# A change to a kernel

A Trainium2 kernel in raw Bass. Each change is traced through the code before it is run; then its result is given, and at the end why.

## The inputs

From the reference program:

~~~python
kernel_name = 'mk_gps_d1_gnn_r8_05a2e4'
~~~

The reference program's inputs, by name, type and shape:

~~~text
x: float32 [6250, 256]
src: int32 [106250]
dst: int32 [106250]
L0_gnn_W1: float32 [256, 256]
L0_gnn_b1: float32 [256]
L0_gnn_W2: float32 [256, 256]
L0_gnn_b2: float32 [256]
L0_gnn_a: float32 [1]
L0_mix_Wqkv: float32 [1536, 256]
L0_mix_Wout: float32 [256, 512]
L0_mix_bout: float32 [256]
L0_ffn_gamma: float32 [256]
L0_ffn_beta: float32 [256]
L0_ffn_Wr: float32 [256, 8]
L0_ffn_br: float32 [8]
L0_ffn_W1: float32 [8, 256, 512]
L0_ffn_b1: float32 [8, 512]
L0_ffn_W2: float32 [8, 512, 256]
L0_ffn_b2: float32 [8, 256]
~~~

## The kernel

This version passes the check below. Parts that the changes do not touch are left out, as marked.

~~~python
import concourse.bass as bass
from concourse import mybir
from contextlib import ExitStack
P = 128
class Chain:
    def __init__(self, engine, semaphore):
        self.engine, self.semaphore, self.count, self.step = engine, semaphore, 0, None
    def __call__(self, instruction):
        self.mark(instruction)
        self.wait()
    def mark(self, instruction):
        instruction.then_inc(self.semaphore, 1)
        self.count += 1
    def wait(self, but=0):
        self.engine.wait_ge(self.semaphore, self.count - but if self.step is None else self.step + (self.count - but))
    def enter(self, i, per_turn):
        self.step, self.per_turn, self.at_entry = i * per_turn, per_turn, self.count
    def leave(self, turns):
        assert self.count - self.at_entry == self.per_turn, (self.count - self.at_entry, self.per_turn)
        self.count, self.step = self.at_entry + self.per_turn * turns, None
def gps_layer(nc, x, src, dst, gnn_w1, gnn_b1, gnn_w2, gnn_b2, gnn_a, wqkv, wout, bout,
              gamma, beta, wr, br, ffn_w1, ffn_b1, ffn_w2, ffn_b2, out):
    f32, i32, f16 = mybir.dt.float32, mybir.dt.int32, mybir.dt.float16
# ... lines 24 to 26 left out
    ds = bass.ds
    N, F = x.shape
    E = src.shape[0]
    KT = F // P
    NB = -(-N // P)
    LAST = N - (NB - 1) * P
    COLS, REST = E // P, E % P
    U = 16
    EC = -(-(COLS + 1) // U) * U
    NC = -(-((E + NB * (P - 1)) // P) // U) * U
    HC = NC // 2
    NW = -(-NC // P)
    TURNS, SORT_TURNS = NC // U, EC // U
    SC_TURNS = 12
    SW = 64
    SC_FROM = 2 * SC_TURNS
    HE = EC // 2
# ... lines 44 to 47 left out
    IB = 4
    FC = F + 1
    RING = 16
    def width(p):
        return FC if p < 2 else F
    def banked(p):
        return 4 if p < 2 else 8
    def group(p):
        return 2 if p < 2 else 4
    SG = 4
    LEAD = 8
    OH = 8
# ... lines 60 to 68 left out
    NE, D, H = ffn_w1.shape
    HT = H // P
    G = 4
    FOLD = 16
    ER = 4
# ... lines 74 to 79 stand in the diff
    ctx = ExitStack()
    with ctx:
        def sb(name, shape, dt):
            return ctx.enter_context(nc.sbuf_tensor(name, shape, dt))
        def sem(name):
            return ctx.enter_context(nc.semaphore(name))
        def dram(name, shape, dt=f32):
            return nc.dram_tensor(name, shape, dt).ap()
        ctx.enter_context(nc.allow_non_contiguous_dma("the last column of edges"))
        PS = ctx.enter_context(nc.psum_tensor("PS", [P, 8, 512], f32))
        tables = [dram(f"table{p}", (NB * P, F)) for p in range(4)]
        blk_dram = [dram(f"blk_dram{o}", (P, NW), i32) for o in range(2)]
# ... lines 92 to 99 left out
        scattered_d = dram("scattered_d", (P * NC, 1), i32)
        skip_d = dram("skip_d", (NB * P, F))
        accs = [sb(f"acc{n}", [P, NB, FC], f32) for n in range(2)]
        REGION = 13000
        region = sb("region", [P, REGION], f32)
        gbuf = sb("gbuf", [P, U, FC], f32)
        ohg = sb("ohg", [P, U, P], f32)
# ... lines 107 to 113 stand in the diff
        iota_1 = sb("iota_1", [P, P], f16)
        iota_w = sb("iota_w", [P, NW], f32)
        lower = sb("lower", [P, P], f32)
        ones = sb("ones", [P, P], f32)
        ident = sb("ident", [P, P], f32)
        cen = sb("cen", [P, P], f32)
        z16 = sb("z16", [P, P], f16)
        inv = sb("inv", [P, 2, NB], f32)
        vecs = sb("vecs", [P, 3, F], f32)
        a_col = sb("a_col", [P, 1], f32)
        gmat = sb("gmat", [P, KT, F], f32)
        def carve(base, sizes):
            views, at = {}, 0
            for name, (shape, dt) in sizes.items():
# ... lines 128 to 132 left out
                if dt is not f32:
# ... lines 134 to 140 left out
            assert at <= base.shape[1], (at, base.shape)
            return views
        acc_flat = [a[:, :, :].rearrange("p b f -> p (b f)") for a in accs]
        gbuf_flat = gbuf[:, :, :].rearrange("p b f -> p (b f)")
        ohg_flat = ohg[:, :, :].rearrange("p b f -> p (b f)")
        ge = carve(ohg_flat, {"ge": ((NW, NB), f32)})["ge"]
        scattered = ohg_flat[:, NW * NB:NW * NB + NC].bitcast(i32)
        r = carve(region, {
            "edges": ((2, EC), i32), "key16": ((EC,), f16), "pos": ((EC,), f32), "chunk0": ((EC,), f32),
            "slot0": ((EC,), f32), "fa0": ((EC,), f32), "fb0": ((EC,), f32)})
        ring1 = carve(region, {"ohc": ((RING, NC), f16), "ohs": ((RING, P), f16), "ti": ((2, EC), i32),
                               "ohv": ((2 * RING, P), f16), "unp": ((NC,), i32)})
        at_ohv = RING * (NC + P) // 2 + 2 * EC
        r["row_of"] = region[:, at_ohv:at_ohv + NB * P // 2].bitcast(f16).rearrange("p (b n) -> p b n", n=P)
        for name in ("ti", "ohv", "unp"):
            r[name] = ring1[name]
        EL = EC + LEAD
        r1 = carve(acc_flat[1], {"chunk1": ((EL,), f32), "slot1": ((EL,), f32), "fa1": ((EL,), f32),
                                 "fb1": ((EL,), f32)})
        ring0 = carve(acc_flat[1][:, 4 * EL:], {"ohc": ((RING, NC), f16), "ohs": ((RING, P), f16)})
        ohc, ohs = [ring0["ohc"], ring1["ohc"]], [ring0["ohs"], ring1["ohs"]]
        r.update(r1)
        edges, key16, pos, ti, row_of = (r[k] for k in ("edges", "key16", "pos", "ti", "row_of"))
        chunk_of = [r["chunk0"], r["chunk1"]]
        slot_of = [r["slot0"], r["slot1"]]
        field_a = [r["fa0"], r["fa1"]]
        field_b = [r["fb0"], r["fb1"]]
        ohv = r["ohv"].rearrange("p (k f) n -> p k f n", f=2)
        small = sb("small", [P, 8, SW], f32)
        nch, endc, first, mean_c, rstd_c, var_c, tmp_c = (small[:, k, :] for k in range(7))
        nega = small[:, 7, 0:1]
        stats7, mv7 = sb("stats7", [P, R7, 6], f32), sb("mv7", [P, R7, 2], f32)
        nch_i = sb("nch_i", [P, 2], i32)
        bw = sb("bw", [P, NW], f32)
        bw_i = sb("bw_i", [P, NW], i32)
        x_sb = acc_flat[1][:, 0:NB * F].rearrange("p (b f) -> p b f", f=F)
# ... lines 177 to 183 stand in the diff
            ln[k] for k in ("behind", "spread", "blocks_before", "blocks_upto", "nch_b"))
        mx = carve(region, {
            "wkv": ((KT, 2 * INNER), f32), "wq": ((PAIRS, F), f32), "woutT": ((PAIRS, F), f32),
# ... lines 187 to 192 left out
        fr = carve(region, {"w1": ((NE, KT, H), f32), "b2r": ((NE, F), f32), "w2g": ((KT, F), f32),
                            "gb": ((2, KT), f32), "wr": ((KT, NE), f32), "br": ((NE,), f32),
                            "skip": ((G, F), f32), "resid": ((G, F), f32)})
        fa_ = carve(acc_flat[0], {"w2": ((NE, HT, F), f32), "b1r": ((NE, H), f32), "shift": ((KT, P), f32)})
# ... lines 197 to 201 left out
        fs = sb("fs", [P, 800], f32)
        sm = carve(fs, {"inv": ((G,), f32), "stats": ((G, 6), f32), "mv": ((G, 2), f32), "rstd": ((5, G), f32), "nega": ((1,), f32),
                        "lg": ((G, NE), f32), "top": ((G, 8), f32), "topi": ((G, 8), u32),
                        "tv": ((2, NB), f32), "key": ((2, NB), f32), "pad": ((1,), f32),
                        "tok": ((NCE + ER,), i32), "dest": ((NCE,), i32), "wgt": ((NCE,), f32),
                        "eid": ((NCE + ER,), i32), "tokb": ((ER,), i32), "destb": ((ER,), i32)})
        fb_ = carve(ohg_flat, {"pos": ((NK,), f32), "run": ((NK,), f32), "oh": ((NK,), f32), "chunk": ((NK,), f32),
                               "slot": ((NK,), f32), "ti": ((2, NK), i32), "val": ((NK,), f32), "w": ((4, NB), f32),
                               "wt": ((2, NB), f32), "cnt": ((NE,), f32), "nch": ((NE,), f32), "nchi": ((2, NE), i32),
                               "endc": ((NE,), f32), "base": ((NE,), f32)})
        fc = carve(gbuf_flat, {"ohs": ((CE7, P), f32), "ohc": ((CE7, NCE), f32), "ohv": ((CE7, 2, NCE), f32)})
        fd = carve(gbuf_flat, {"iw": ((NCE + ER,), f32), "ge": ((NCE + ER, NE), f32), "ew": ((NCE + ER,), f32),
                               "dummy": ((NCE,), f32), "none": ((NCE,), f32), "a": ((NCE,), f32)})
        fe = carve(gbuf_flat, {"xg": ((ER, F), f32), "h": ((2, H), f32), "hT": ((2, H), f32), "y": ((ER, F), f32)})
        xT = carve(ohg_flat, {"xT": ((2, F), f32)})["xT"]
        yl = [gbuf_flat[:, n * 2 * G * F:(n + 1) * 2 * G * F].rearrange("p (b j f) -> p b j f", b=G, j=2) for n in range(2)]
        s_pad, s_const, s_raw = sem("s_pad"), sem("s_const"), sem("s_raw")
        s_edges, s_x, s_w, s_vec = sem("s_edges"), sem("s_x"), sem("s_w"), sem("s_vec")
        s_dve, s_pool = sem("s_dve"), sem("s_pool")
        s_bw = [sem(f"s_bw{o}") for o in range(2)]
        s_mask, s_hist, s_nch, s_first, s_carry, s_rank, s_put = [
            sem(n) for n in ("s_mask", "s_hist", "s_nch", "s_first", "s_carry", "s_rank", "s_put")]
        s_bwd, s_bwr = [[sem(f"{n}{o}") for o in range(2)] for n in ("s_bwd", "s_bwr")]
        s_oh, s_ohs, s_sorted, s_idx = [[sem(f"{n}{o}") for o in range(2)] for n in ("s_oh", "s_ohs", "s_sorted", "s_idx")]
        s_used = sem("s_used")
# ... lines 227 to 235 stand in the diff
        s_hz, s_hr = sem("s_hz"), sem("s_hr")
        s_wkv, s_wkvc, s_xtl, s_kv, s_sq, s_var, s_sdv, s_kn, s_dots = [
            sem(n) for n in ("s_wkv", "s_wkvc", "s_xtl", "s_kv", "s_sq", "s_var", "s_sdv", "s_kn", "s_dots")]
        s_dz, s_dcp, s_pp, s_ppc, s_gm, s_gmc = [sem(n) for n in ("s_dz", "s_dcp", "s_pp", "s_ppc", "s_gm", "s_gmc")]
        s_sl, s_mix, s_res, s_st = [sem(n) for n in ("s_sl", "s_mix", "s_res", "s_st")]
        s_wd, s_wl, s_settled = [sem(n) for n in ("s_wd", "s_wl", "s_settled")]
        s_fw = sem("s_fw")
        (s_gt, s_gtc, s_u, s_z, s_v1, s_d1, s_fold, s_shift, s_xf, s_xfd, s_xfree, s_xft, s_xftc, s_lg, s_lgc,
         s_ei, s_ed, s_ex, s_ecnt, s_etot, s_eoh, s_eohv, s_eused, s_eopen, s_esort, s_iw, s_ready,
         s_it, s_t1e, s_c1, s_up, s_b1, s_ge, s_t2, s_c2, s_dn, s_b2, s_scl, s_yfreed, s_add, s_od) = [sem(n) for n in (
# ... lines 246 to 248 left out
        s_fl = [sem(f"s_fl{n}") for n in range(2)]
        s_ys = [sem(f"s_ys{k}") for k in range(ER)]
# ... lines 251 to 257 stand in the diff
            j = k % banked(p)
            return PS[:, 4 + j, 0:FC] if p < 2 else PS[:, 4 + j // 2, (j % 2) * F:(j % 2 + 1) * F]
        def rows(d, b, n=1):
            return d[ds(b * P, n * P), :].rearrange("(b p) f -> p b f", p=P)
        def by_group(engine, first, second, third, link=None, links=0):
# ... lines 263 to 265 left out
            with engine.Fori(0, (NG - 2) // 2) as i:
                if link is not None:
                    link.enter(i, links)
# ... lines 269 to 272 left out
            if link is not None:
                link.leave((NG - 2) // 2)
# ... lines 275 to 280 left out
        def settle(engine):
            engine.sem_inc(s_settled, 1)
        block = ctx.enter_context(nc.Block())
        @block.sync
        def _(sp):
            sp.wait_ge(s_pad, 2)
            for n, e in enumerate((dst, src)):
                sp.dma_start(edges[:, n, 0:COLS], e[0:COLS * P].rearrange("(p c) -> p c", p=P)).then_inc(s_edges, 16)
# ... lines 289 to 292 left out
            sp.dma_start(ln["w1"], gnn_w1.rearrange("(k p) f -> p k f", p=P)).then_inc(s_w, 16)
# ... lines 294 to 305 left out
            sp.dma_start(scattered_d.rearrange("(p c) a -> p (c a)", c=NC), scattered).then_inc(s_emptied, 16)
            sp.wait_ge(s_wkvc, 2)
            sp.dma_start(wkv_d, ln["wkv"]).then_inc(s_wd, 16)
            sp.dma_start(wout_d, ln["woutT"]).then_inc(s_wd, 16)
            for b in range(NB + 2):
                if b < NB:
                    sp.wait_ge(s_xn, b + 1)
                    sp.dma_start(xn_d[b * P:(b + 1) * P, :], ln["xn"][:, b % R7, :]).then_inc(s_lnd[PART_OF[b % R7]], 16)
                if b >= 2:
                    sp.wait_ge(s_t1c, b - 1)
                    sp.dma_start(tables[0][(b - 2) * P:(b - 1) * P, :], ln["t1"][:, (b - 2) % R7, :]).then_inc(s_lnd[PART_OF[(b - 2) % R7]], 16)
                if b < NB:
                    sp.wait_ge(s_xtc, b + 1)
                    sp.dma_start(xt_d[b * P:(b + 1) * P, :], ln["xt"][:, b % R7, :]).then_inc(s_lnd[PART_OF[b % R7]], 16)
            chunk_blocks(1)
            for h in range(2):
                sp.wait_ge(s_sc[h], SC_TURNS * U * 16)
            sp.dma_start(scattered, scattered_d.rearrange("(p c) a -> p (c a)", c=NC)).then_inc(s_scattered, 16)
            def store_table(p):
                for n in range(NR7):
                    sp.wait_ge(s_fin, p * NR7 + n + 1)
                    sp.dma_start(rows(tables[p + 1], n * R7, R7), accs[p % 2][:, n * R7:(n + 1) * R7, 0:F]).then_inc(s_tab, 16)
            sp.wait_ge(s_idx[1], 1)
            sp.wait_ge(s_ohs[1], EC + LEAD)
            sp.wait_ge(s_wd, 32)
            sp.dma_start(mx["wkv"].rearrange("p a b -> p (a b)"), wkv_d).then_inc(s_wl, 16)
            sp.dma_start(mx["woutT"].rearrange("p a b -> p (a b)"), wout_d).then_inc(s_wl, 16)
            sp.dma_start(mx["wq"], wqkv[0:INNER, :].rearrange("(q p) c -> p q c", p=P)).then_inc(s_wl, 16)
            store_table(0)
            with sp.Fori(0, NB) as i:
                sp.wait_ge(s_kv, i + 1)
                settle(sp)
# ... lines 338 to 340 left out
            with sp.Fori(0, NB) as i:
# ... lines 342 to 345 left out
                settle(sp)
# ... lines 347 to 349 left out
                settle(sp)
# ... lines 351 to 353 left out
            sp.dma_start(fr["b2r"], ffn_b2.rearrange("(a e) f -> a e f", a=1).broadcast_to([P, NE, F])).then_inc(s_fw, 16)
# ... lines 355 to 357 left out
            sp.dma_start(fr["br"], br.unsqueeze(0).broadcast_to([P, NE])).then_inc(s_fw, 16)
            sp.wait_ge(s_tab, 48 * NR7)
            sp.dma_start(fa_["w2"], ffn_w2.rearrange("e (t p) f -> p e t f", p=P)).then_inc(s_fw, 16)
            sp.dma_start(fa_["b1r"], ffn_b1.rearrange("(a e) f -> a e f", a=1).broadcast_to([P, NE, H])).then_inc(s_fw, 16)
# ... lines 362 to 376 left out
            sp.sem_inc(s_yfreed, ER)
# ... lines 378 to 381 left out
            for k in range(ER):
                sp.wait_ge(s_g[k], XG0 + 16 * (NCE // ER + 1))
# ... lines 384 to 391 left out
        def _(pool):
            link = Chain(pool, s_pool)
            gp = nc.gpsimd
            gp.memset(edges, NB * P).then_inc(s_pad, 1)
            gp.memset(x_sb[:, NB - 1, :], 0.0).then_inc(s_pad, 1)
            gp.memset(scattered, 0).then_inc(s_empty, 1)
# ... lines 398 to 401 left out
            iota(iota_1[:, :], P, 1, 0).then_inc(s_const, 1)
            iota(iota_c[:, :], NC, 0, 0).then_inc(s_const, 1)
            iota(iota_w[:, :], NW, 0, NW).then_inc(s_const, 1)
            gp.memset(ones[:, :], 1.0).then_inc(s_const, 1)
            gp.memset(z16[:, :], 0.0).then_inc(s_const, 1)
# ... lines 407 to 412 left out
            link(gp.memset(behind[:, :], -1.0))
            gp.affine_select(out=behind[:, :], in_=behind[:, :], compare_op=ALU.is_ge, fill=0.0, base=0,
                             pattern=[[-1, P]], channel_multiplier=1).then_inc(s_const, 1)
            link(gp.memset(spread[:, :], 0.0))
            link(gp.memset(spread[:, NB - 1:NB], 1.0))
            gp.memset(spread[:, NB - 1 + HALF:NB + HALF], 1.0).then_inc(s_const, 1)
            link(gp.memset(blocks_before[:, 0:HALF], 1.0))
            link(gp.memset(blocks_before[:, HALF:P], 0.0))
            gp.affine_select(out=blocks_before[:, 0:HALF], in_=blocks_before[:, 0:HALF], compare_op=ALU.is_gt, fill=0.0, base=0,
                             pattern=[[1, HALF]], channel_multiplier=-1).then_inc(s_const, 1)
            link(gp.memset(blocks_upto[:, :], 1.0))
            gp.affine_select(out=blocks_upto[:, :], in_=blocks_upto[:, :], compare_op=ALU.is_ge, fill=0.0, base=0,
                             pattern=[[1, SW]], channel_multiplier=-1).then_inc(s_const, 1)
            link(gp.memset(row_of[:, :, :], 0.0))
            link(gp.affine_select(out=row_of[:, :, :], in_=row_of[:, :, :], compare_op=ALU.not_equal, fill=float(P), base=0,
                                  pattern=[[-1, NB], [0, P]], channel_multiplier=1))
            gp.affine_select(out=row_of[:, :, :], in_=row_of[:, :, :], compare_op=ALU.not_equal, fill=1.0, base=-HALF,
                             pattern=[[-1, NB], [0, P]], channel_multiplier=1).then_inc(s_const, 1)
            pool.wait_ge(s_const, 13)
            link(gp.tensor_copy(cen[:, :], ident[:, :]))
            for h in range(P // DH):
                q = cen[h * DH:(h + 1) * DH, h * DH:(h + 1) * DH]
                link(gp.tensor_scalar(q, q, -1.0 / DH, None, ALU.add))
            link(gp.memset(sm["pad"], 0.0))
            gp.affine_select(out=sm["pad"], in_=sm["pad"], compare_op=ALU.is_gt, fill=float(NE), base=LAST,
                             pattern=[[0, 1]], channel_multiplier=-1).then_inc(s_const, 1)
# ... lines 439 to 471 stand in the diff
                pool.wait_ge(s_lnd[n], NR7 * PART[n] * 48)
            pool.wait_ge(s_wd, 32)
# ... lines 474 to 476 left out
            pool.wait_ge(s_idx[1], 1)
# ... lines 478 to 487 left out
            gp.iota(fb_["val"], pattern=[[1, 2], [2 * P, NB]], base=1, channel_multiplier=2,
                    allow_small_or_imprecise_dtypes=True).then_inc(s_ei, 1)
            with pool.Fori(0, NK // CE7) as i:
                pool.wait_ge(s_eoh, i + 1)
                for f, v in enumerate((fb_["val"], fb_["wt"].rearrange("p j b -> p (j b)"))):
                    if f == 0:
                        gp.tensor_tensor(fc["ohv"][:, :, 0, :], fc["ohc"], v[:, ds(i * CE7, CE7)].unsqueeze(2).broadcast_to([P, CE7, NCE]), ALU.mult).then_inc(s_eohv, 1)
            pool.wait_ge(s_esort, 1)
            gp.iota(fd["iw"], pattern=[[1, NCE + ER]], base=0, channel_multiplier=0, allow_small_or_imprecise_dtypes=True).then_inc(s_iw, 1)
            gp.iota(fd["dummy"], pattern=[[P, NCE]], base=2 * NB * P + 1, channel_multiplier=1, allow_small_or_imprecise_dtypes=True).then_inc(s_iw, 1)
            def gather(k, count):
                pool.wait_ge(s_it, count)
                settle(pool)
                gp.indirect_dma_start(fe["xg"][:, k, :], None, xf_d, bass.IndirectOffsetOnAxis(sm["tokb"][:, k:k + 1], 0)).then_inc(s_g[k], 16)
# ... lines 502 to 505 left out
            with pool.Fori(0, NCE // ER) as i:
                for k in range(ER):
                    gather(k, i * ER + (ER + k + 1))
                    pool.wait_ge(s_scl, i * ER + (k + 1))
                    settle(pool)
                    gp.indirect_dma_start(ye_d, bass.IndirectOffsetOnAxis(sm["destb"][:, k:k + 1], 0), fe["y"][:, k, :], None).then_inc(s_ys[k], 16)
        @block.scalar
        def _(act):
# ... lines 514 to 517 left out
            A(ln["wkv"], PS[:, 0:4, :].rearrange("p a b -> p (a b)"), ACT.Copy).then_inc(s_wkvc, 1)
            A(ln["woutT"], PS[:, 4:6, :].rearrange("p a b -> p (a b)"), ACT.Copy).then_inc(s_wkvc, 1)
# ... lines 520 to 522 left out
            def normalized(b):
# ... lines 524 to 526 left out
                A(ln["xn"][:, b % R7, :], x_sb[:, b, :], ACT.Identity,
                  bias=mean_c[:, b:b + 1], scale=rstd_c[:, b:b + 1]).then_inc(s_xn, 1)
            normalized(0)
            for b in range(NB + 2):
                if b + 1 < NB:
                    normalized(b + 1)
                act.wait_ge(s_rank, NB + b + 1)
                if b >= 2:
                    A(ln["t1"][:, (b - 2) % R7, :], PS[:, 6 + b % 2, 0:F], ACT.Copy).then_inc(s_t1c, 1)
                if b < NB:
                    A(ln["xt"][:, b % R7, :], PS[:, 4 + b % 2, 0:F], ACT.Copy).then_inc(s_xtc, 1)
            def sort_column(o, i, k):
                c = i * U + k
# ... lines 540 to 569 stand in the diff
                    act.wait_ge(s_kv, i + 2)
                    A(mx["sq"].rearrange("p h d -> p (h d)"), PS[:, 0:2, :].rearrange("p a b -> p (a b)"), ACT.Square).then_inc(s_sq, 1)
# ... lines 572 to 579 stand in the diff
                    act.wait_ge(s_fin, NR7 + n - 1)
                a = accs[1][:, n * R7:(n + 1) * R7, 0:F]
                A(negative[n % 2], a, ACT.Relu, scale=-1.0)
# ... lines 583 to 588 left out
                    m = A(mx["dots"][s, q, s], PS[s, 2, q * P + h * DH:q * P + (h + 1) * DH], ACT.Copy)
            m.then_inc(s_dcp, 1)
            act.wait_ge(s_pp, 1)
# ... lines 592 to 611 stand in the diff
            def act_second(q, par, n):
                low = xh[par][:, 0:n, :]
                act.wait_ge(s_z, q + 1)
                act.wait_ge(s_xfree, q + 1)
                settle(act)
# ... lines 617 to 620 left out
                settle(act)
# ... lines 622 to 641 left out
            with act.Fori(0, NCE // ER) as i:
                for k in range(ER):
                    act.wait_ge(s_t2, i * ER + (k + 1))
# ... lines 645 to 647 left out
                    act.wait_ge(s_b2, i * ER + (k + 3))
                    A(fe["y"][:, k, :], fe["y"][:, k, :], ACT.Copy, scale=sm["wgt"][:, ds(i * ER + k, 1)]).then_inc(s_scl, 1)
# ... lines 650 to 657 left out
        def _(dve):
# ... lines 659 to 677 left out
            def block_mask(b):
                TS(ln["mask"][:, b % MR, :], key16, float(b), None, ALU.is_equal).then_inc(s_mask, 1)
            def histogram(o):
                for b in range(NB):
                    if b >= MR:
                        dve.wait_ge(s_hist, o * NH + (b - MR) // 2 + 1)
                    block_mask(b)
            def carries(o):
                dve.wait_ge(s_hist, (o + 1) * NH)
# ... lines 687 to 699 left out
                TS(ln["carry"], ti[:, 1, :], first[:, 0:1], None, ALU.add).then_inc(s_carry, 1)
            def put(o, b):
                dve.wait_ge(s_rank, o * NB + b + 1)
                if b:
                    dve.wait_ge(s_put, o * NB + b)
                settle(dve)
                V.copy_predicated(pos.rearrange("p (h c) -> p h c", h=2),
                                  ln["mask"][:, b % MR, :].bitcast(u16).rearrange("p (h c) -> p h c", h=2),
                                  PS[:, 2 * (b % 2):2 * (b % 2) + 2, 0:HE]).then_inc(s_put, 1)
# ... lines 709 to 722 left out
            def fields(o):
                key, other = edges[:, o, :], edges[:, 1 - o, :]
# ... lines 725 to 727 left out
                link(V.tensor_copy(chunk_of[o][:, 0:EC], ti[:, 1, :]))
                link(TS(ti[:, 1, :], ti[:, 0, :], P - 1, None, ALU.bitwise_and))
                link(V.tensor_copy(slot_of[o][:, 0:EC], ti[:, 1, :]))
                link(TS(ti[:, 0, :], other, 2, None, ALU.logical_shift_right))
                link(V.tensor_copy(field_a[o][:, 0:EC], ti[:, 0, :]))
                link(TS(ti[:, 0, :], other, 3, 8, ALU.bitwise_and, ALU.logical_shift_left))
                link(TS(ti[:, 1, :], key, P - 1, None, ALU.bitwise_and))
                if o:
                    for v in (chunk_of[o], slot_of[o], field_a[o], field_b[o]):
                        m = V.memset(v[:, EC:EL], 0.0)
                    link(m)
                link(STT(out=field_b[o][:, 0:EC], in0=ti[:, 1, :], scalar=1.0, in1=ti[:, 0, :], op0=ALU.add, op1=ALU.add))
            dve.wait_ge(s_edges, 64)
            dve.wait_ge(s_const, N_CONST)
            keys(0)
            histogram(0)
# ... lines 744 to 746 left out
            c = slice(0, SC_FROM * U)
            link(STT(out=ln["place"], in0=slot_of[0][:, c], scalar=float(NC), in1=chunk_of[0][:, c], op0=ALU.mult, op1=ALU.add))
            STT(out=ln["edge"], in0=field_a[0][:, c], scalar=1024.0, in1=field_b[0][:, c], op0=ALU.mult, op1=ALU.add).then_inc(s_places, 1)
            chunk_numbers(0)
            dve.wait_ge(s_x, 32)
            with dve.Fori(0, NR7) as i:
                link.enter(i, 3)
# ... lines 754 to 756 left out
                settle(dve)
# ... lines 758 to 760 left out
                link(V.tensor_copy(ln["mv"][:, ds(i * R7, R7), :], mv7[:, :, :]))
            link.leave(NR7)
            TS(var_c[:, 0:NB], ln["mv"][:, :, 1], EPS, None, ALU.add).then_inc(s_stat, 1)
# ... lines 764 to 767 left out
            STT(out=mean_c[:, 0:NB], in0=ln["mv"][:, :, 0], scalar=-1.0, in1=rstd_c[:, 0:NB], op0=ALU.mult, op1=ALU.mult).then_inc(s_ln, 1)
            def sort_column(o, i, k):
                c = i * U + k
                if o == 0 and k % SG == 0:
                    dve.wait_ge(s_used, (i - SC_FROM) * (U // SG) + (k // SG + 1))
                TS(ohc[o][:, k % RING, :], iota_c[:, :], chunk_of[o][:, ds(c, 1)], None, ALU.is_equal)
                TS(ohs[o][:, k % RING, :], iota_h[:, :], slot_of[o][:, ds(c, 1)], None, ALU.is_equal).then_inc(s_oh[o], 1)
            def unpack(o):
                dve.wait_ge(s_sorted[o], 1)
                a, b = ti.rearrange("p a b -> p (a b)")[:, 0:NC], r["unp"]
                link(V.tensor_copy(a.rearrange("p (h c) -> p h c", h=2), PS[:, 0:2, 0:HC]))
                link(V.tensor_copy(b.rearrange("p (h c) -> p h c", h=2), PS[:, 2:4, 0:HC]))
                if o == 0:
                    dve.wait_ge(s_scattered, 16)
                    t = idx[o][:, 0:NC]
# ... lines 783 to 786 left out
                link(TS(idx[o][:, 0:NC], b, 255, None, ALU.bitwise_and))
                link(V.tensor_copy(dl[o][:, 0:NC], idx[o][:, 0:NC]))
                V.memset(idx[o][:, NC:NC + U], 0)
                link(V.memset(dl[o][:, NC:NC + U], 0.0))
                link(TS(a, a, 2, None, ALU.logical_shift_left))
                link(TS(b, b, 8, None, ALU.logical_shift_right))
                TT(idx[o][:, 0:NC], a, b, ALU.bitwise_or).then_inc(s_idx[o], 1)
# ... lines 794 to 797 left out
            dve.wait_ge(s_xn, NB)
            dve.wait_ge(s_xpad, 16)
# ... lines 800 to 806 stand in the diff
            def block_numbers(p, i):
                return nc.values_load_multi_w_load_instructions(
                    blk_row[p % 2][0:1, ds(i * U, U)], engines=(DVE,), min_val=0, max_val=NB - 1,
                    skip_runtime_bounds_check_because="computed on the chip as a minimum with NB - 1")[1]
            def add_chunk(p, i, k, block_of):
                if k % group(p) == 0:
                    dve.wait_ge(s_mm[p], i * (U // group(p)) + (k // group(p) + 1))
                dve.wait_ge(s_acc[p], i * U + (U + k))
                a = accs[p % 2][:, ds(block_of[k], 1), 0:width(p)].rearrange("p a f -> p (a f)")
                TT(a, a, chunk_sum(p, k), ALU.add).then_inc(s_acc[p], 1)
            def one_hots(p, i, h):
# ... lines 818 to 835 stand in the diff
                            body(i, k)
                        if p:
                            one_hot(p, i, k + OH)
                        elif k == 1:
                            one_hots(p, i, 1)
# ... lines 841 to 848 stand in the diff
                    link(TS(inv[:, p, :], accs[p][:, :, F], 1.0, None, ALU.max))
                    link(V.reciprocal(inv[:, p, :], inv[:, p, :]))
# ... lines 851 to 858 left out
            dve.wait_ge(s_bwr[0], 16)
            dve.wait_ge(s_bwr[1], 16)
            dve.wait_ge(s_zero, 2)
            for c in range(LEAD):
                sort_column(1, 0, c)
            acc_pass(0, 0, SORT_TURNS, lambda i, k: sort_column(1, i, k + LEAD))
            acc_pass(0, SORT_TURNS, TURNS)
            unpack(1)
            finish_mean(0)
            def kv_body(i, k):
                ss = [mx["ss"][:, n, :] for n in range(4)]
# ... lines 870 to 878 left out
                if k == 15:
                    link.wait()
                    TT(mx["kv"], PS[:, 0:2, :].rearrange("p a (h d) -> p (a h) d", d=DH),
# ... lines 882 to 888 stand in the diff
            dve.wait_ge(s_dots, 1)
            link(TS(nega, a_col[:, 0:1], -1.0, None, ALU.mult))
# ... lines 891 to 903 left out
            def res_body(i, k):
                if k == 8:
                    dve.wait_ge(s_mix, i + 2)
                    dve.wait_ge(s_sl, i * 48 + 48)
                    link(TT(mx["rs"], mx["xb"], PS[:, 0, 0:F], ALU.add))
# ... lines 909 to 915 stand in the diff
            def fold_beta(i, k):
                if k == 8:
                    dve.wait_ge(s_fold, i - FOLD + 2)
                    b = fa_["b1r"][:, ds(i - FOLD, 1), :].rearrange("p a h -> p (a h)")
                    TT(b, b, PS[:, 0, :], ALU.add).then_inc(s_shift, 1)
            acc_pass(3, 0, FOLD)
# ... lines 922 to 927 left out
            TT(fr["br"], fr["br"], PS[:, 1, 0:NE], ALU.add).then_inc(s_shift, 1)
            acc_pass(3, FOLD, FOLD + NE, fold_beta)
            acc_pass(3, FOLD + NE, TURNS)
            dve.wait_ge(s_acc[3], NC + U)
# ... lines 932 to 1015 left out
            with dve.Fori(0, NK // CE7) as i:
# ... lines 1017 to 1020 left out
                TT(fc["ohc"], iota_c[:, 0:NCE].unsqueeze(1).broadcast_to([P, CE7, NCE]), wide(fb_["chunk"], NCE), ALU.is_equal).then_inc(s_eoh, 1)
# ... lines 1022 to 1038 left out
            TS(sm["eid"], fd["ew"], float(NE - 1), None, ALU.min).then_inc(s_ready, 1)
# ... lines 1040 to 1055 left out
            with dve.Fori(0, NCE // ER) as i:
                es = experts_of(i)
                for k in range(ER):
                    w_ = i * ER + k
                    dve.wait_ge(s_t1e, w_ + 1)
                    token_numbers(k, w_ + ER)
# ... lines 1062 to 1073 left out
        def _(pe):
            MM, TR = nc.tensor.matmul, nc.tensor.transpose
            pe.wait_ge(s_const, N_CONST)
            def signal(semaphore):
                pe.drain().then_inc(semaphore, 1)
            def histogram(o):
                for b in range(NB):
                    pe.wait_ge(s_mask, 2 * o * NB + b + 1)
                    for h in range(2):
# ... lines 1083 to 1089 stand in the diff
                MM(PS[:, 3, 0:NB], nch_b[:, :], blocks_upto[:, 0:NB], start=True, stop=True)
                signal(s_first)
                pe.wait_ge(s_carry, o + 1)
            def rank(o, b):
                pe.wait_ge(s_mask, (2 * o + 1) * NB + b + 1)
                if b >= 2:
                    pe.wait_ge(s_put, o * NB + b - 1)
# ... lines 1097 to 1108 stand in the diff
                for q in range(2 * PAIRS):
                    MM(PS[:, kt * 2 + q // PAIRS, (q % PAIRS) * P:(q % PAIRS + 1) * P],
                       raw["wkv"][:, q, kt * P:(kt + 1) * P], cen[:, :], start=True, stop=True)
# ... lines 1112 to 1115 left out
            signal(s_wkv)
# ... lines 1117 to 1120 left out
            for b in range(NB + 2):
                if b < NB:
                    pe.wait_ge(s_xn, b + 1)
# ... lines 1124 to 1130 stand in the diff
                        MM(PS[:, 6 + (b - 1) % 2, 0:F], ln["xt"][:, (b - 1) % R7, kt * P:(kt + 1) * P],
                           ln["w1"][:, kt, :], start=kt == 0, stop=kt == KT - 1)
            def open_sort(o):
                for f in range(2):
                    for h in range(2):
                        MM(PS[:, 2 * f + h, 0:HC], z16[:, :], iota_c[:, 0:HC], start=True, stop=False)
                if o == 0:
                    pe.sem_inc(s_used, RING // SG)
            def sort_column(o, i, k):
                pe.wait_ge(s_ohs[o], (i - sort_from[o]) * U + (k + 1))
                for f in range(2):
                    for h in range(2):
# ... lines 1143 to 1149 stand in the diff
                        MM(PS[:, 2 * f + h, 0:HC], z16[:, :], iota_c[:, 0:HC], start=False, stop=True)
# ... lines 1151 to 1180 stand in the diff
            close_sort(1)
            product_pass(0, SORT_TURNS, TURNS)
            def dots():
                kv = mx["kv"].rearrange("p h d -> p (h d)")
                for q in range(PAIRS):
                    MM(PS[:, 2, q * P:(q + 1) * P], kv[:, INNER + q * P:INNER + (q + 1) * P],
                       kv[:, q * P:(q + 1) * P], start=False, stop=False, skip_group_check=True)
            def kv_body(i, k):
                if k in (3, 5):
# ... lines 1190 to 1193 left out
                    for kt in range(KT):
                        MM(PS[:, h, :], mx["xt"][:, kt, :], mx["wkv"][:, kt, h * INNER:(h + 1) * INNER],
                           start=kt == 0, stop=kt == KT - 1)
                    if h == 1:
                        signal(s_kv)
                if k == 9:
                    dots()
            pe.wait_ge(s_idx[1], 1)
            pe.wait_ge(s_wl, 48)
            pe.sem_inc(s_kv, 1)
            MM(PS[:, 2, :], z16[:, :], iota_c[:, 0:512], start=True, stop=False, skip_group_check=True)
            product_pass(1, 0, NB, kv_body)
# ... lines 1206 to 1233 left out
            def fold_body(i, k):
                if k == 4:
                    pe.wait_ge(s_shift, i - FOLD + 3)
# ... lines 1237 to 1295 left out
            MM(PS[:, 0, 64:64 + NE], ones[:, :], fb_["cnt"], start=True, stop=True).then_inc(s_etot, 1)
# ... lines 1297 to 1306 left out
            MM(PS[:, 0, 0:2 * NCE], z16[:, :], iota_c[:, 0:2 * NCE], start=False, stop=True).then_inc(s_esort, 1)
# ... lines 1308 to 1311 left out
            def turn_x(k, count):
                pe.wait_ge(s_g[k % ER], XG0 + count)
# ... lines 1314 to 1360 left out
~~~

## The check

Each version is built for the chip and then run in the instruction-level simulator with its race detector on. The run must end, and the outputs must be finite and agree with the reference within bounds. A version can fail by a data race, a semaphore race, a deadlock, NaN or inf, wrong values, a read of memory that it has not written, or a refusal by the build. The simulator fills memory that was never written with NaN and refuses most reads of bytes that still belong to an earlier tile.

## Change 1, to the kernel above

~~~diff
--- before.py
+++ after.py
@@ -74,6 +74,7 @@
     NCE = -(-((2 * N + NE * (P - 1)) // P) // ER) * ER
     CE7 = 7
     NG = NB // G
+    assert U // IB == ER and OH % IB == 0
     assert NB % R7 == 0 and NB == NG * G + 1 and NG % 2 == 0 and SORT_TURNS % 2 == 0 and HC <= 512
     assert NB < SORT_TURNS and NB < TURNS and SC_FROM * U <= COLS
     assert NB < HALF and HE <= 512 and NC <= 2048
@@ -107,7 +108,6 @@
         idx = [sb(f"idx{o}", [P, NC + U], i32) for o in range(2)]
         dl = [sb(f"dl{o}", [P, NC + U], f16) for o in range(2)]
         blk_row = [sb(f"blk_row{o}", [1, P * NW], i32) for o in range(2)]
-        idxb = sb("idxb", [P, U], i32)
         iota_c = sb("iota_c", [P, NC], f16)
         iota_f = sb("iota_f", [P, P], f32)
         iota_h = sb("iota_h", [P, P], f16)
@@ -177,7 +177,7 @@
         ln = carve(acc_flat[0], {
             "xn": ((R7, F), f32), "xt": ((R7, F), f32), "t1": ((R7, F), f32), "mv": ((NB, 2), f32),
             "w1": ((KT, F), f32), "wkv": ((KT * 2 * INNER,), f32), "woutT": ((PAIRS * F,), f32),
-            "place": ((SC_FROM * U,), i32), "edge": ((SC_FROM * U,), i32), "places": ((2, U), i32), "edges": ((2, U), i32),
+            "place": ((SC_FROM * U,), i32), "edge": ((SC_FROM * U,), i32),
             "mask": ((MR, EC), f16), "carry": ((EC,), f16), "behind": ((P,), f16), "spread": ((NB - 1 + P,), f16),
             "blocks_before": ((P,), f16), "blocks_upto": ((SW,), f16), "nch_b": ((P,), f16)})
         behind, spread, blocks_before, blocks_upto, nch_b = (
@@ -227,9 +227,8 @@
         s_stat, s_sd, s_ln, s_xn, s_xtc, s_t1c, s_xpad = [
             sem(n) for n in ("s_stat", "s_sd", "s_ln", "s_xn", "s_xtc", "s_t1c", "s_xpad")]
         s_lnd = [sem(f"s_lnd{n}") for n in range(3)]
-        s_g = [sem(f"s_g{k}") for k in range(U)]
-        s_idxb, s_ohg, s_mm, s_acc = [
-            [sem(f"{n}_{p}") for p in range(4)] for n in ("s_idxb", "s_ohg", "s_mm", "s_acc")]
+        s_g = [sem(f"s_g{k}") for k in range(U // IB)]
+        s_ohg, s_mm, s_acc = [[sem(f"{n}_{p}") for p in range(4)] for n in ("s_ohg", "s_mm", "s_acc")]
         s_zero, s_fin, s_tab = sem("s_zero"), sem("s_fin"), sem("s_tab")
         s_empty, s_emptied, s_places, s_scattered = [sem(n) for n in ("s_empty", "s_emptied", "s_places", "s_scattered")]
         s_sc = [sem(f"s_sc{h}") for h in range(2)]
@@ -251,7 +250,7 @@
         s_yl = [sem(f"s_yl{k}") for k in range(2)]
         sort_from = (SC_FROM, 0)
         N_CONST = 14
-        XG0 = 4 * TURNS * 16
+        XG0 = 4 * TURNS * IB * 16
         N_VEC = 4 * 16
         N_FW = 9 * 16
         def chunk_sum(p, k):
@@ -439,33 +438,24 @@
             def memset_acc(p):
                 gp.memset(accs[p % 2][:, :, :], 0.0).then_inc(s_zero, 1)
             def gather_pass(p):
-                with pool.Fori(0, TURNS) as i:
-                    for k in range(U):
-                        if k % IB == 0:
-                            pool.wait_ge(s_idxb[p], i * (U // IB) + (k // IB + 1))
-                            pool.wait_ge(s_acc[p], i * U + (k + IB))
-                            settle(pool)
-                        gp.indirect_dma_start(gbuf[:, k, 0:F], None, tables[p],
-                                              bass.IndirectOffsetOnAxis(idxb[:, k:k + 1], 0)).then_inc(s_g[k], 16)
-            def scatter(h, c):
-                link(gp.tensor_copy(ln["places"][:, h, :], ln["place"][:, ds(c, U)]))
-                link(gp.tensor_copy(ln["edges"][:, h, :], ln["edge"][:, ds(c, U)]))
-                settle(pool)
-                for k in range(U):
-                    gp.indirect_dma_start(scattered_d, bass.IndirectOffsetOnAxis(ln["places"][:, h, k:k + 1], 0),
-                                          ln["edges"][:, h, k:k + 1], None).then_inc(s_sc[h], 16)
+                pool.wait_ge(s_idx[p % 2], 1)
+                for c in range(NC):
+                    pool.wait_ge(s_acc[p], c + 1)
+                    gp.indirect_dma_start(gbuf[:, c % U, 0:F], None, tables[p],
+                                          bass.IndirectOffsetOnAxis(idx[p % 2][:, c:c + 1], 0)).then_inc(s_g[c % U // IB], 16)
+            def scatter(i, h):
+                if i:
+                    pool.wait_ge(s_sc[h], i * (U * 16))
+                for c in range((2 * i + h) * U, (2 * i + h + 1) * U):
+                    gp.indirect_dma_start(scattered_d, bass.IndirectOffsetOnAxis(ln["place"][:, c:c + 1], 0),
+                                          ln["edge"][:, c:c + 1], None).then_inc(s_sc[h], 16)
             pool.wait_ge(s_wkvc, 2)
             gp.memset(gbuf[:, :, F:FC], 1.0).then_inc(s_zero, 1)
             pool.wait_ge(s_emptied, 16)
             pool.wait_ge(s_places, 1)
-            for h in range(2):
-                scatter(h, h * U)
-            with pool.Fori(1, SC_TURNS) as i:
-                link.enter(i - 1, 4)
+            for i in range(SC_TURNS):
                 for h in range(2):
-                    pool.wait_ge(s_sc[h], i * (U * 16))
-                    scatter(h, i * 2 * U + h * U)
-            link.leave(SC_TURNS - 1)
+                    scatter(i, h)
             for h in range(2):
                 pool.wait_ge(s_sc[h], SC_TURNS * U * 16)
             for n in range(3):
@@ -540,30 +530,17 @@
                 act.wait_ge(s_oh[o], (i - sort_from[o]) * U + (k + 1))
                 A(ohv[:, k % RING, 0, :], ohs[o][:, k % RING, :], ACT.Copy, scale=field_a[o][:, ds(c, 1)])
                 A(ohv[:, k % RING, 1, :], ohs[o][:, k % RING, :], ACT.Copy, scale=field_b[o][:, ds(c, 1)]).then_inc(s_ohs[o], 1)
-            with act.Fori(SC_FROM, SORT_TURNS) as i:
+            for i in range(SC_FROM, SORT_TURNS):
                 for k in range(U):
                     sort_column(0, i, k)
-            def row_numbers(p, i, h):
-                act.wait_ge(s_acc[p], i * U + (IB * h + IB))
-                nc.scalar.copy(idxb[:, IB * h:IB * h + IB], idx[p % 2][:, ds(i * U + IB * h, IB)]).then_inc(s_idxb[p], 1)
-            def idx_pass(p, start, end, body=None):
-                if start == 0:
-                    if p:
-                        act.wait_ge(s_idxb[p - 1], (U // IB) * TURNS + 1)
-                    row_numbers(p, 0, 0)
-                with act.Fori(start, end) as i:
+            def turns(start, end, body):
+                for i in range(start, end):
                     for k in range(U):
-                        if k < U // IB - 1:
-                            row_numbers(p, i, k + 1)
-                        if k == IB:
-                            row_numbers(p, i + 1, 0)
-                        if body is not None:
-                            body(i, k)
+                        body(i, k)
             act.wait_ge(s_idx[0], 1)
             for c in range(LEAD):
                 sort_column(1, 0, c)
-            idx_pass(0, 0, SORT_TURNS, lambda i, k: sort_column(1, i, k + LEAD))
-            idx_pass(0, SORT_TURNS, TURNS)
+            turns(0, SORT_TURNS, lambda i, k: sort_column(1, i, k + LEAD))
             act.wait_ge(s_fin, NR7)
             def with_kv(i, k):
                 if k == 7:
@@ -572,8 +549,7 @@
                 if k == 10:
                     act.wait_ge(s_var, i + 1)
                     A(mx["ss"][:, 1, :], mx["ss"][:, 0, :], ACT.Sqrt).then_inc(s_sdv, 1)
-            idx_pass(1, 0, NB, with_kv)
-            idx_pass(1, NB, TURNS)
+            turns(0, NB, with_kv)
             for n in range(NR7):
                 act.wait_ge(s_hz, n + 1)
                 if n >= 2:
@@ -592,20 +568,16 @@
             A(mx["pp"].rearrange("p a b -> p (a b)"), PS[:, 0:2, :].rearrange("p a b -> p (a b)"), ACT.Copy).then_inc(s_ppc, 1)
             act.wait_ge(s_gm, 1)
             A(gmat[:, :, :].rearrange("p a b -> p (a b)"), PS[:, 3, :], ACT.Copy, scale=1.0 / N).then_inc(s_gmc, 1)
-            idx_pass(2, 0, TURNS)
             def fold_gamma(i, k):
                 if k == 12:
                     act.wait_ge(s_fold, i - FOLD + 2)
-                    settle(act)
                     for kt in range(KT):
                         w = fr["w1"][:, ds(i - FOLD, 1), kt, :].rearrange("p a h -> p (a h)")
                         A(w, w, ACT.Copy, scale=fr["gb"][:, 0, kt:kt + 1])
-            idx_pass(3, 0, FOLD)
             act.wait_ge(s_fold, 1)
             for kt in range(KT):
                 A(fr["wr"][:, kt, :], fr["wr"][:, kt, :], ACT.Copy, scale=fr["gb"][:, 0, kt:kt + 1])
-            idx_pass(3, FOLD, FOLD + NE, fold_gamma)
-            idx_pass(3, FOLD + NE, TURNS)
+            turns(FOLD, FOLD + NE, fold_gamma)
             def act_first(q, par, n):
                 act.wait_ge(s_gt, q + 1)
                 A(fg["gT"][:, :, 0:n * P], PS[:, 0:2, 0:n * P], ACT.Copy).then_inc(s_gtc, 1)
@@ -800,7 +772,7 @@
             fields(1)
             dve.wait_ge(s_bwd[0], 16)
             chunk_numbers(1)
-            with dve.Fori(SC_FROM, SORT_TURNS) as i:
+            for i in range(SC_FROM, SORT_TURNS):
                 for k in range(U):
                     sort_column(0, i, k)
             unpack(0)
@@ -818,18 +790,18 @@
                 TT(ohg[:, 8 * h:8 * h + 8, :], iota_1[:, :].unsqueeze(1).broadcast_to([P, 8, P]),
                    dl[p % 2][:, ds(i * U + 8 * h, 8)].unsqueeze(2).broadcast_to([P, 8, P]), ALU.is_equal).then_inc(s_ohg[p], 1)
             def one_hot(p, i, k):
-                TS(ohg[:, k % U, :], iota_1[:, :], dl[p % 2][:, ds(i * U + k, 1)], None, ALU.is_equal).then_inc(s_ohg[p], 1)
-            def acc_pass(p, start, end, body=None, links=0):
+                m = TS(ohg[:, k % U, :], iota_1[:, :], dl[p % 2][:, i * U + k:i * U + k + 1], None, ALU.is_equal)
+                if k % IB == IB - 1:
+                    m.then_inc(s_ohg[p], 1)
+            def acc_pass(p, start, end, body=None):
                 if start == 0:
                     if p == 0:
                         one_hots(p, 0, 0)
                     else:
-                        dve.wait_ge(s_ohg[p - 1], 2 * TURNS + 1 if p == 1 else NC + OH)
+                        dve.wait_ge(s_ohg[p - 1], 2 * TURNS + 1 if p == 1 else (NC + OH) // IB)
                         for k in range(OH):
                             one_hot(p, 0, k)
-                with dve.Fori(start, end) as i:
-                    if links:
-                        link.enter(i - start if start else i, links)
+                for i in range(start, end):
                     block_of = block_numbers(p, i)
                     for k in range(U):
                         if body is not None:
@@ -841,8 +813,6 @@
                         elif k == 9:
                             one_hots(p, i + 1, 0)
                         add_chunk(p, i, k, block_of)
-                if links:
-                    link.leave(end - start)
             def inverse(p):
                 dve.wait_ge(s_acc[p], NC + U)
                 if p < 2:
@@ -882,7 +852,7 @@
                        ss[2].unsqueeze(2).broadcast_to([P, 2 * HEADS, DH]), ALU.mult).then_inc(s_kn, 1)
             V.memset(mx["kv"], 0.0).then_inc(s_kn, 1)
             dve.wait_ge(s_zero, 3)
-            acc_pass(1, 0, NB, kv_body, links=6)
+            acc_pass(1, 0, NB, kv_body)
             acc_pass(1, NB, TURNS)
             inverse(1)
             dve.wait_ge(s_vec, N_VEC)
@@ -909,7 +879,7 @@
                     link(TT(mx["rs"], mx["rs"], vecs[:, 1, :], ALU.add))
                     TT(mx["sk"], mx["xnb"], vecs[:, 2, :], ALU.add).then_inc(s_res, 1)
             dve.wait_ge(s_zero, 4)
-            acc_pass(2, 0, NB, res_body, links=2)
+            acc_pass(2, 0, NB, res_body)
             acc_pass(2, NB, TURNS)
             finish_mean(2)
             dve.wait_ge(s_zero, 5)
@@ -1083,7 +1053,7 @@
                         m = MM(PS[:, h, 0:HE], spread[:, NB - 1 - b:NB - 1 - b + P], ln["mask"][:, b % MR, h * HE:(h + 1) * HE],
                                start=b == 0, stop=b == NB - 1)
                     if b % 2 or b == NB - 1:
-                        signal(s_hist)
+                        m.then_inc(s_hist, 1)
             def first_chunks(o):
                 pe.wait_ge(s_nch, o + 1)
                 MM(PS[:, 2, 0:NB], blocks_before[:, :], nch_b[:, 0:NB], start=True, stop=True)
@@ -1097,12 +1067,12 @@
                 for h in range(2):
                     bank = PS[:, 2 * (b % 2) + h, 0:HE]
                     MM(bank, behind[:, :], ln["mask"][:, b % MR, h * HE:(h + 1) * HE], start=True, stop=False)
-                    MM(bank, row_of[:, b, :], ln["carry"][:, h * HE:(h + 1) * HE], start=False, stop=True)
+                    m = MM(bank, row_of[:, b, :], ln["carry"][:, h * HE:(h + 1) * HE], start=False, stop=True)
+                m.then_inc(s_rank, 1)
             histogram(0)
             first_chunks(0)
             for b in range(NB):
                 rank(0, b)
-                signal(s_rank)
             pe.wait_ge(s_put, NB)
             pe.wait_ge(s_raw, 32)
             for kt in range(KT):
@@ -1124,7 +1094,8 @@
                     for kt in range(KT):
                         TR(PS[:, 4 + b % 2, kt * P:(kt + 1) * P], ln["xn"][:, b % R7, kt * P:(kt + 1) * P], ident[:, :])
                     rank(1, b)
-                signal(s_rank)
+                else:
+                    signal(s_rank)
                 if 1 <= b <= NB:
                     pe.wait_ge(s_xtc, b)
                     for kt in range(KT):
@@ -1143,7 +1114,7 @@
                         m = MM(PS[:, 2 * f + h, 0:HC], ohv[:, k % RING, f, :], ohc[o][:, k % RING, h * HC:(h + 1) * HC],
                                start=False, stop=False)
                 if o == 0 and k % SG == SG - 1:
-                    signal(s_used)
+                    m.then_inc(s_used, 1)
             def close_sort(o):
                 for f in range(2):
                     for h in range(2):
@@ -1151,30 +1122,31 @@
                 signal(s_sorted[o])
             pe.wait_ge(s_put, 2 * NB)
             open_sort(0)
-            with pe.Fori(SC_FROM, SORT_TURNS) as i:
+            for i in range(SC_FROM, SORT_TURNS):
                 for k in range(U):
                     sort_column(0, i, k)
             close_sort(0)
             def product_pass(p, start, end, body=None, columns=False):
                 if start == 0:
                     pe.sem_inc(s_acc[p], U)
-                with pe.Fori(start, end) as i:
+                for i in range(start, end):
                     for k in range(U):
-                        if p:
-                            pe.wait_ge(s_ohg[p], i * U + (k + 1))
-                        elif k % 8 == 0:
+                        if p == 0 and k % 8 == 0:
                             pe.wait_ge(s_ohg[p], i * 2 + (k // 8 + 1))
-                        pe.wait_ge(s_g[k], (i + (p * TURNS + 1)) * 16)
+                        if p and k % IB == 0:
+                            pe.wait_ge(s_ohg[p], i * (U // IB) + (k // IB + 1))
+                        if k % IB == 0:
+                            pe.wait_ge(s_g[k // IB], (i + (p * TURNS + 1)) * (IB * 16))
                         if k % group(p) == 0:
                             pe.wait_ge(s_acc[p], i * U + (U + k + group(p) - banked(p)))
-                        MM(chunk_sum(p, k), ohg[:, k, :], gbuf[:, k, 0:width(p)], start=True, stop=True)
+                        m = MM(chunk_sum(p, k), ohg[:, k, :], gbuf[:, k, 0:width(p)], start=True, stop=True)
+                        if k % group(p) == group(p) - 1:
+                            m.then_inc(s_mm[p], 1)
                         if body is not None:
                             body(i, k)
-                        if k % group(p) == group(p) - 1:
-                            signal(s_mm[p])
-                            if columns:
-                                for c in range(k + 1 - group(p), k + 1):
-                                    sort_column(1, i, c)
+                        if columns and k % group(p) == group(p) - 1:
+                            for c in range(k + 1 - group(p), k + 1):
+                                sort_column(1, i, c)
             pe.wait_ge(s_idx[0], 1)
             open_sort(1)
             product_pass(0, 0, SORT_TURNS, columns=True)
~~~

### Trace

1. The hunks, in order.
- An assertion `U // IB == ER and OH % IB == 0` is added.
- `idxb` is removed, and so are `places` and `edges` from `ln`.
- `s_g` shrinks from 16 to 4 semaphores, `s_idxb` goes, and `XG0` becomes `4 * TURNS * IB * 16`.
- Pool gathers and scatters are unrolled and read `idx`, `place` and `edge` directly. Their `settle` calls go.
- Act loses `row_numbers` and `idx_pass`. `turns` runs only the bodies. `fold_gamma` loses its `settle`.
- DVE passes are unrolled, `s_ohg[p]` for p>=1 counts fours, and `links` goes.
- PE puts increments of `s_hist`, `s_rank`, `s_used` and `s_mm` on matmuls instead of drains. Its loops are unrolled, and it waits on `s_g`, and for p>=1 on `s_ohg`, once per four chunks.

2. Constants: 16 // 4 = 4 = ER and 8 % 4 = 0, so the assertion holds. Each `s_g[j]` gets 4 gathers of 16, which is 64 per turn and 4*TURNS*64 over four passes. That equals `XG0`. The expert gathers use `s_g[k]` for k<4, and their waits start from `XG0`. All four names exist.

3. Can a wait on the shared `s_g[j]` be met by a mixture of gathers? The Trainium skill's page on DMA warns that two DMAs in flight on one semaphore can fill an intermediate count. PE waits for `(i + (p * TURNS + 1)) * 64`. In pass 0, turn 0, j=0, gathers 0..3 bring exactly 64, and the wait is for all of it. Gather 16 also counts on `s_g[0]` and needs `s_acc[0] >= 17`. The start value is 16 from PE, so chunk 0 has been added, hence multiplied, hence PE has passed that wait. In a middle turn i=5, j=2, gather 16*6+8=104 needs `s_acc >= 105`, which is 89 adds, so chunk 88 is in; that is the chunk at which PE waited for j=2. The last turn has no successor within the pass. The next pass opens with `s_acc[p+1] >= 1`, given by PE's `sem_inc` after all its pass-p waits. No count is mixed.

4. Is the gbuf slot free when gather c writes it? Chunk c-16 was the last reader of slot c % 16. `s_acc >= c+1` means c-15 adds are done, so chunk c-16 is added, and DVE added it after `s_mm`. Within a pass this is exact.
At a pass boundary PE's `sem_inc` is a sequencer operation and does not by itself show that matmuls ended. Pass 1 reads `tables[1]`, stored by SP after `s_fin`, which follows the last add. The Pool wait on `s_tab` would be in lines 478 to 487, left out. The old index chain also never waited for the store, so it could not have stood in for that wait.

5. Are the offsets valid? `idx[o]` is written by `unpack(o)`, and the last write carries `s_idx[o]`; the earlier ones to columns below NC go through `link`. Pool waits `s_idx[p % 2]`. Printed lines write `idx` nowhere else. `idx[...][:, c:c+1]` is an int32 [P,1] column, the same form as the old one, with c at most NC-1. For scatter, c runs to 24*16-1 = 383, the last column of `place`. `place` goes through `link` and `edge` carries `s_places`, for which Pool waits. Both stay alive until Pool waits `SC_TURNS * U * 16`. Throttling: turn i waits i*256, the full sum of everything issued on that semaphore so far.

6. The missing `settle` calls increment `s_settled`, which no printed line waits for. Waits directly precede SP DMAs elsewhere. Their purpose is not visible, and a small risk stays.

7. DVE `s_ohg[p]`, p>=1. The prologue k=0..7 increments at 3 and 7, giving 2. Turn 0, body k=3, makes hot 11 and count 3. PE wants 1, 2, 3, 4 at k=0, 4, 8, 12. In turn i it wants 4i+j+1, which covers hots through 16i+4j+3. At the end the count is (NC+8)/4, the new constant. Pass 1 still waits for pass 0's 2*TURNS+1. DVE is strict FIFO, so the fourth write's completion follows the other three.
Does the overwrite hold? Hot k+8 replaces chunk k-8, and the add of k-1 already waited for a later product. It holds. PE needs hots up to k+3 for a group while DVE leads by 8 at k, so there is no cycle: for group 4 (k=16) DVE has made hot 19 at k=11, and that needs only products through 11.

8. PE increments on matmuls. The skill's tensor page says matmuls complete in program order, and its PSUM page asks for the increment on the producer. `s_hist`: m is the h=1 product. `s_used`: m is the last of four. `s_rank`: in the second loop, the increment for b<NB sits after the transposes and after the t1 products of the previous iteration, so Act's reads of banks 4..7 are covered. b=NB and NB+1 take the `else` drain. Totals are NB and NB+2, as before.

9. `s_mm` now fires before `body`. Who relied on the drain covering body products? DVE rewrites `mx["kv"]` at k=15 after the k=12 wait for chunk 15's product, which follows `dots()` at k=9. The kv products have their own `s_kv`. Sort columns were already after the signal: DVE at k overwrites a column 8 back, and the product of chunk k-1 follows the column products through k-3 in order. With p=3, `fold_body` at k=4 has `s_fold`. Chunk sums of p>=2 in banks 4..7: PE writes k..k+3 after chunk k-5 is added, while DVE reads k-4..k-1 in the other two banks. No bank is shared.

10. Act without its pacing by `s_acc`. `sort_column(1, ...)` still waits `s_oh[1]`, set by DVE only after the ring slot was consumed, so `ohv` is safe. `with_kv`: `sq` of turn i+1 is written after turn i's `s_var`; the DVE reduction that reads `sq` precedes it, though its lines are left out. `ss[1]` of turn i+1 waits for a later `s_var`, behind DVE's use in turn i. `fold_gamma` still waits `s_fold` i-FOLD+2. The region's first reuse is behind `s_fin >= NR7`. Later stages wait `s_hz` and `s_gt` signals, which stem from pass ends.

11. `link` in unrolled bodies: `step` is None, so `wait` uses the plain running `count`, right for straight code. Passes no longer enter, and the remaining Fori loops keep their own enter and leave.

12. `block_numbers` now loads 16 registers at each unrolled turn, not at nine sites. Nine sites are 144 values already, so some reuse exists; whether loop exit or liveness frees them is not printed. The skill does not say. This is the main build risk.

13. Weighing: no printed fault was found. The riskiest new access is the unthrottled-looking gather into `gbuf[:, c % U]`, closed by `pool.wait_ge(s_acc[p], c + 1)`, together with the shared `s_g`. What remains is register use in the unrolled DVE code and the unseen `settle` purpose. The forecast is a pass.

Verdict before the run: it passes the check (chance of passing: 79 in 100).

### Result

The version failed with a data race.

~~~text
RaceCondition: Single-core race (core 0)
WRITE(acc1) without proper synchronization with prior op READ(acc1) which is Activation instruction #2713, but this WRITE is only synchronized with Activation instructions through #2712.
Prior Instruction I-20146 : ACT Activation wait:S[s_oh1]>=833 out=[dt.float16@region_set+19456:[[26000, 128], [1, 128]]] in=[dt.float16@region_set+14080:[[26000, 128], [1, 128]], 0, dt.float32@acc1_set+2512:[[12593, 128], [1, 1]], 0] func=ActivationFunctionType.Copy 
Current Instruction I-5398 :  PL Memset wait:S[s_idx1]>=1 out=[dt.float32@acc1_set:[[12593, 128], [1, 12593]]] mode=Const constant=0  update:S[s_zero]++1
~~~

## Trying a fix

Pool's memset of `acc1` waits only for `s_idx1` >= 1, and that orders it after Act #2712. Act #2713 is the copy that waits `s_oh1` >= 833, so it belongs to column 832. Its scale is `field_a[1]`, at 2*840 + 832 = 2512 in `acc1`, so EC is 832. With LEAD 8, Act runs 840 columns, but PE consumes only 832 before `close_sort(1)`. DVE's `unpack(1)` waits `s_sorted[1]` and raises `s_idx[1]`, which leaves columns 832 to 839 uncovered. The removed `row_numbers` calls followed them on Act and reached Pool through `s_idxb`. SP alone waits `s_ohs[1]` for EC + LEAD. The same chain covered DVE. A wait before `unpack(1)` covers DVE and everything behind `s_idx[1]`.

~~~diff
--- before.py
+++ after.py
@@ -834,4 +834,5 @@
             acc_pass(0, 0, SORT_TURNS, lambda i, k: sort_column(1, i, k + LEAD))
             acc_pass(0, SORT_TURNS, TURNS)
+            dve.wait_ge(s_ohs[1], EC + LEAD)
             unpack(1)
             finish_mean(0)
~~~

DVE has made all 840 one-hots before this wait, and Act needs only those to reach 840, so no cycle forms. `s_idx[1]` then implies that Act's last reads of `acc1` have ended, and later DVE writes to `region` follow them too. No count or space changes. The remaining risk is another order that the removed index copies gave between Act and Pool or DVE in passes 1 to 3, perhaps in left-out lines, or register use. A pass is more likely. Chance of passing: 73 in 100.

The patched version passed the check.

The run confirms that the wait before `unpack(1)` closes the reported race with no deadlock; the patched version was not run on a chip. It cures the fault and gives up the overlap of `unpack(1)` with Act's padding columns. "Act's last reads of `acc1` have ended" is false: Act's Relu reads `accs[1]` later. SP's wait on `s_ohs[1]` is now redundant.

## Why change 1 failed

The rule, from the message, is that a write needs synchronization with the prior read of the same bytes. A chain through a consumer orders only the work which that consumer waited for, and PE stops before the padding columns.

Before the change, Activation issued the `row_numbers` of the turns after 51, except the first group of turn 52, behind all padding columns, and Pool waited for those before gathering. The call of `gather_pass(0)` and the memset of `acc1` are in left-out lines, so that the gathers stand before the memset is inferred.

By the code, a chip would likely not be harmed by the reported pair (not run): PE multiplies nothing that the padding columns write into `ohv`.

The trace in hindsight. Step 10 went wrong. It set out to examine Activation without its pacing, then closed `sort_column(1, ...)` with "so `ohv` is safe". It looked at the ring that is written and not at the operands that are read: `scale=field_a[o][:, ds(c, 1)]` lies in `acc_flat[1]`, which `memset_acc` clears. No step listed what Pool's removed wait on `s_idxb[p]` had ordered beyond the `idxb` bytes. SP's `sp.wait_ge(s_ohs[1], EC + LEAD)` was the printed clue that the padding columns need a wait of their own; the patched version gives DVE the same one.

Step 10's sentence that the region's first reuse is behind `s_fin >= NR7` is also false: SP loads `mx["wkv"]` into `region` behind `s_idx[1]`, `s_ohs[1]` and `s_wd`, before any wait on `s_fin`.

Step 9 has a slip. In pass 1 `group(p)` is 2, so DVE waits for chunk 15's product at k = 14, not k = 12. The order before the k = 15 body still holds. Step 12's register worry stopped neither build: the failing version reached a race report, and the patched version passed.

To carry over. When a change deletes a wait or the signal it waits for, list every earlier instruction on the signalling engine that the wait also ordered. Check lookahead or padding iterations in particular, since the consumer's own chain may stop before them.
